# A change to a kernel

A Trainium2 kernel in raw Bass. Each change is traced through the code before it is run; then its result is given, and at the end why.

## The inputs

From the reference program:

~~~python
kernel_name = 'mk_conv_seq_d4_conv_nchw512_r2_53d69e'
~~~

The reference program's inputs, by name, type and shape:

~~~text
x: float32 [8, 256, 32, 32]
L0_conv_concepts: float32 [128, 32]
L0_conv_w_theta: float32 [32, 256]
L0_conv_w_phi: float32 [32, 256]
L0_conv_w_g: float32 [32, 256]
L0_conv_w_o: float32 [256, 32]
L0_conv_gamma_sa: float32 []
L0_conv_gamma_moca: float32 []
L1_conv_conv_w: float32 [10, 256]
L1_conv_conv_b: float32 [10]
L1_conv_lin1_w: float32 [40, 10]
L1_conv_lin2_w: float32 [10, 40]
L1_conv_gamma: float32 [1]
L2_conv_gn_scale: float32 [256]
L2_conv_gn_bias: float32 [256]
L2_conv_w_qkv: float32 [768, 256]
L2_conv_b_qkv: float32 [768]
L2_conv_w_proj: float32 [256, 256]
L2_conv_b_proj: float32 [256]
L3_conv_norm_w: float32 [256]
L3_conv_norm_b: float32 [256]
L3_conv_qkv_w: float32 [768, 256]
L3_conv_qkv_b: float32 [768]
L3_conv_proj_w: float32 [256, 256]
L3_conv_proj_b: float32 [256]
~~~

## The kernel

This version passes the check below. Parts that the changes do not touch are left out, as marked.

~~~python
from contextlib import ExitStack
import concourse.bass as bass
from concourse import mybir
B, C, N, P = 8, 256, 1024, 128
CT = C // P
HALF = 512
MT = N // P
D = 32
# ... lines 9 to 15 stand in the diff
NORM_PARTS = 4
NHEAD = C // D
EPS = 1e-5
QK_COLS = CT * 2 * 2 * P
V_COLS = CT * C
P_COLS = CT * C
W3_COLS = CT * 3 * C
class Tally:
    def __init__(self):
        self.base, self.k = 0, 0
    def add(self, n=1):
        self.k += n
        return self.base + self.k
# ... lines 29 to 35 stand in the diff
    def leave(self, turns):
        assert self.k == self.per
        self.base, self.k = self.start + turns * self.per, 0
def wait(eng, sem, value):
    if isinstance(value, int) and value <= 0:
        return
    eng.wait_ge(sem, value)
def wait_apart(eng, sem, value, passed):
    if isinstance(value, int) and value <= 0:
        return
    eng.wait_ge(sem, value)
    if not isinstance(value, int):
        eng.sem_inc(passed, 1)
DVE_COST = {"v": 7, "post": 6, "stats": 25, "gn": 6, "qk": 15, "max": 6}
def window_jobs(post=False, prep=False, nxt=True, gn=False):
    jobs = [[] for _ in range(STEPS)]
# ... lines 52 to 63 left out
    if nxt:
        tiles = [("max", h, t, half) for h in range(H) for t in range(MT) for half in range(2)]
        load = [sum(DVE_COST[j[0]] for j in step) + 9 * (s % MT in range(1, 1 + NORM_PARTS))
                for s, step in enumerate(jobs)]
        steps = range(2, STEPS - 1)
# ... lines 69 to 76 left out
def program(nc, x, w_l0, w_o, concepts, concepts_t, gammas, conv_w, conv_wt, conv_b, lin1_t, lin2_t,
            qk_pack, v_pack, p_pack, w3_pack, b3_row, p3_pack, consts, out):
    f32, f32r = mybir.dt.float32, mybir.dt.float32r
    ALU, ACT, AX = mybir.AluOpType, mybir.ActivationFunctionType, mybir.AxisListType
    x_d = x.rearrange("b (t p) n -> b p t n", p=P)
    out_d = out.rearrange("b (t p) n -> b p t n", p=P)
    ctx = ExitStack()
    with ctx:
        def sb(name, shape, dt=f32):
            return ctx.enter_context(nc.sbuf_tensor(name, shape, dt))
        def sem(name):
            return ctx.enter_context(nc.semaphore(name))
        X = sb("X", [P, B, CT, N])
        QS = [sb(f"QS{i}", [3 * D + 2, H, N], f32r) for i in range(2)]
        KS = [sb(f"KS{i}", [3 * D + 2, H, N], f32r) for i in range(2)]
        HI = sb("HI", [P, 2, N], f32r)
        LO = sb("LO", [P, 2, N], f32r)
        VT = [sb(f"VT{i}", [P, MT, P]) for i in range(2)]
        PR = sb("PR", [P, 4, 2 * HALF])
        ACC = sb("ACC", [P, 2, 2 * HALF])
        OHU = [sb(f"OHU{i}", [P, 2, HALF]) for i in range(2)]
        OH = [[OHU[i][:, h, :] for h in range(2)] for i in range(2)]
        RC = sb("RC", [P, HALF])
# ... lines 100 to 103 left out
        ONES = sb("ONES", [P, P])
        XIN, XRES, XN = X[:, 0], X[:, 1], X[:, 2]
        WREG = X[:, 3].rearrange("p t n -> p (t n)")
        WREG2 = X[:, 4].rearrange("p t n -> p (t n)")
        WREG3 = X[:, 6].rearrange("p t n -> p (t n)")
# ... lines 109 to 113 left out
        WV_ALL = WREG[:, 1152:1152 + V_COLS + C]
        WV = WV_ALL[:, 0:V_COLS].rearrange("p (t c) -> p t c", t=CT)
        BV = WV_ALL[:, V_COLS:V_COLS + C]
        WP_ALL = WREG2[:, 0:P_COLS + CT]
        WP = WP_ALL[:, 0:P_COLS].rearrange("p (t c) -> p t c", t=CT)
        BP = WP_ALL[:, P_COLS:P_COLS + CT]
        P3_ALL = WREG2[:, 1024:1024 + P_COLS + 3 * CT]
        WP3 = P3_ALL[:, 0:P_COLS].rearrange("p (t c) -> p t c", t=CT)
        BP3 = P3_ALL[:, P_COLS:P_COLS + CT]
        GNS3 = P3_ALL[:, P_COLS + CT:P_COLS + 2 * CT]
# ... lines 124 to 130 stand in the diff
        VC = [HI[:, 1, C * n:C * n + C].bitcast(f32) for n in range(4)]
        S3 = [sb(f"S3{n}", [P, NHEAD, NHEAD]) for n in range(2)]
        M3 = sb("M3", [P, NHEAD])
        R3 = sb("R3", [P, 2, NHEAD])
        O3 = [LO[:, 1, C * n:C * n + C].bitcast(f32) for n in range(2)]
# ... lines 136 to 147 left out
        CST = sb("CST", [P, 3 * P + H])
        IDENT, GROUP, BLOCK, BMASK = (CST[:, 0:P], CST[:, P:2 * P], CST[:, 2 * P:3 * P], CST[:, 3 * P:3 * P + H])
        WL0 = sb("WL0", [P, CT, 3 * D])
        WO = sb("WO", [P, H, C])
# ... lines 152 to 154 left out
        CW = sb("CW", [P, C])
        CW3 = sb("CW3", [P, C])
# ... lines 157 to 164 left out
        E = PR[:, 0:2, :].rearrange("p a (j q) -> p (a j) q", q=P)
        PT = PR[:, 2:4, :].rearrange("p a (j q) -> p (a j) q", q=HALF)
# ... lines 167 to 174 left out
        NRM = PR[:, 0, :]
        NRI = PR[:, 1, :]
        PRB = PR[:, 2, :]
        PSM = sb("PSM", [P, 2])
        POOLED = sb("POOLED", [P, 1])
        PM = sb("PM", [P, H])
# ... lines 181 to 190 stand in the diff
        scaled = sem("scaled")
        ring_full = sem("ring_full")
        ring_free = sem("ring_free")
        dve_step = sem("dve_step")
        stage_ready = sem("stage_ready")
# ... lines 196 to 198 left out
        rows_in = sem("rows_in")
        st_full = sem("st_full")
        exp_done = sem("exp_done")
        pool_used = sem("pool_used")
        av_done = sem("av_done")
# ... lines 204 to 208 left out
        pe_ready = sem("pe_ready")
# ... lines 210 to 221 left out
        passed = sem("passed")
        y_out = sem("y_out")
        w3_in = sem("w3_in")
        qkv3 = sem("qkv3")
        copied3 = sem("copied3")
        k_used3 = sem("k_used3")
        s_ready3 = sem("s_ready3")
        e_done3 = sem("e_done3")
        p_ready3 = sem("p_ready3")
        pv_done3 = sem("pv_done3")
# ... lines 232 to 234 left out
        block = ctx.enter_context(nc.Block())
        def iteration(i, window, tallies, turns=None):
            u = 2 * i + 2
            last = isinstance(i, int) and i == B - 1
            first = isinstance(i, int) and i == 0
            window(u, 0, window_jobs(post=not first, prep=not last, gn=not last), i)
# ... lines 241 to 244 left out
            for t in range(MT):
                slot(b, t)
        @block.sync
        def _(sp):
            def load(dst, src, s):
# ... lines 250 to 256 stand in the diff
                        load(QS[par][D * j:D * j + D, h, :].bitcast(f32), q[rows, 0, :].bitcast(f32), stk[h])
                        load(KS[par][D * j:D * j + D, h, :].bitcast(f32), k[rows, 1, :].bitcast(f32), stk[h])
            def rows(u, par):
                for h in range(H):
                    wait(sp, negmax_ready, H * u + h + 1)
                    for r, src in ((3 * D, NMH), (3 * D + 1, NML)):
                        load(QS[par][r:r + 1, h, :].rearrange("o (p t) -> o p t", t=MT).bitcast(f32),
                             src[:, h, :].bitcast(f32), rows_in)
            load(CST[:, :], consts, w_in)
            load(WL0[:, :, :], w_l0.rearrange("(t p) o -> p t o", p=P), w_in)
            for b in range(H):
                load(X[:, b], x_d[b], x_in[0])
            load(GAM[:, :], gammas.broadcast_to([P, 3]), w_in)
            load(CON[:, :], concepts, w_in)
            sp.wait_ge(zeroed, 1)
            load(CWT[:, :, 0:K], conv_wt.rearrange("(t p) o -> p t o", p=P), w_in)
            load(L2T[:, 0:K], lin2_t, w_in)
            for j in range(H):
                load(WO[D * j:D * j + D, j, :], w_o, w_in)
                load(CONT[D * j:D * j + D, j, :], concepts_t, w_in)
                load(CW[D * j:D * j + K, :], conv_w, w_in)
                load(CB[D * j:D * j + K, :], conv_b, w_in)
                load(L1T[D * j:D * j + K, :], lin1_t, w_in)
            for b in range(H, B):
                load(X[:, b], x_d[b], x_in[1])
# ... lines 282 to 285 left out
            for g in range(2):
                sp.wait_ge(x_final, g + 1)
                for b in range(H * g, H * g + H):
                    load(out_d[b], X[:, b], x_out)
            sp.wait_ge(x_out, 16 * B)
            load(XIN, out_d[0], xin_in)
            load(WQK_ALL, qk_pack, wqk_in)
            load(WV_ALL, v_pack, wv_in)
            stacks(2, 0)
# ... lines 295 to 301 stand in the diff
                first, last = isinstance(i, int) and i == 0, isinstance(i, int) and i == B - 1
                if not last:
                    wait_apart(sp, xn_ready, CT * (i + 1), passed)
                    load(XIN, out_d[i + 1] if isinstance(i, int) else out_d[bass.ds(i + 1, 1)][0], xin_in)
                stacks(u + 1, 1)
                if not first:
                    wait_apart(sp, y_ready, i, passed)
                    load(out_d[i - 1] if isinstance(i, int) else out_d[bass.ds(i - 1, 1)][0], XRES, y_out)
# ... lines 310 to 312 left out
                wait_apart(sp, y_out, 16 * i, passed)
                load(XRES, out_d[i] if isinstance(i, int) else out_d[bass.ds(i, 1)][0], xres_in)
# ... lines 315 to 317 left out
            with sp.Fori(1, B - 1) as i:
                sp_iteration(i)
            sp_iteration(B - 1)
            sp.wait_ge(xn_ready, CT * B)
            load(XIN, out_d[0], xin_in)
            sp.wait_ge(y_ready, B)
            load(out_d[B - 1], XRES, y_out)
            sp.wait_ge(y_out, 16 * B)
            load(XRES, out_d[0], xres_in)
            def sp_batch(b):
                wait_apart(sp, xn_ready, CT * (B + b + 1), passed)
                load(XIN, out_d[b + 1] if isinstance(b, int) else out_d[bass.ds(b + 1, 1)][0], xin_in)
            def sp_store(b):
                wait_apart(sp, y_ready, B + b + 1, passed)
                load(out_d[b] if isinstance(b, int) else out_d[bass.ds(b, 1)][0], XRES, y_out)
                wait_apart(sp, y_out, 16 * (B + b + 1), passed)
# ... lines 334 to 341 stand in the diff
            sp.wait_ge(y_out, 16 * 2 * B)
        @block.tensor
        def _(pe):
            ring = Tally()
# ... lines 346 to 352 stand in the diff
            def qk_l0(g, which, half):
                dst = bank()
                for t in range(CT):
                    for j in range(H):
                        last = mm(dst[D * j:D * j + D, :], WL0[:, t, D * which:D * which + D],
                                  X[:, H * g + j, t, HALF * half:HALF * half + HALF],
                                  start=(t == 0), stop=(t == CT - 1))
                last.then_inc(ring_full, 1)
            def v_l0(g, part):
                dst = bank()
                for m in range(4):
                    mt = 4 * part + m
                    for j in range(H):
                        for t in range(CT):
                            last = mm(dst[:, P * m + D * j:P * m + D * j + D],
                                      X[:, H * g + j, t, P * mt:P * mt + P], WL0[:, t, 2 * D:3 * D],
                                      start=(t == 0), stop=(t == CT - 1))
                last.then_inc(ring_full, 1)
            def max_scores(u, par, h, t, half):
                if t == 0 and half == 0:
# ... lines 373 to 395 stand in the diff
                              start=(mt == 0), stop=(mt == MT - 1))
                if mt in POOL_TILES:
                    last.then_inc(av_done, 1)
            def sums(u, s):
                half, mt = s // MT, s % MT
                if mt not in POOL_TILES:
                    for h in range(H):
                        last = mm(SUM[D * h:D * h + D, :], ONES[:, 0:D],
                                  PR[:, (2 * s + h // 2) % 4, HALF * (h % 2):HALF * (h % 2) + HALF],
                                  start=(mt == FIRST_SUMMED), stop=False)
                    last.then_inc(av_done, 1)
                if mt == MT - 1:
                    wait(pe, pool_used, 2 * POOL_SUMS * (2 * u + half + 1))
                    for h in range(H):
                        last = mm(SUM[D * h:D * h + D, :], ONES[:, 0:D],
                                  ACC[:, h // 2, HALF * (h % 2):HALF * (h % 2) + HALF], start=False, stop=True)
                    last.then_inc(half_done, 1)
            def v_product(u, part, batch, unit):
                dst = bank()
                if part == 0:
                    pe.wait_ge(wv_in, 16)
                for m in range(4):
                    mt = 4 * part + m
                    for t in range(CT):
                        last = mm(dst[:, P * m:P * m + P], XN[:, t, P * mt:P * mt + P],
                                  WV[:, t, P * unit:P * unit + P], start=(t == 0), stop=(t == CT - 1))
                last.then_inc(ring_full, 1)
            def qk_product(which, half, batch, unit):
                dst = bank()
# ... lines 425 to 431 left out
            def group_sums(k, batch):
                dst = bank()
                wait(pe, gn_ready, 2 * batch + k + 1)
                mm(dst[:, 0:CT], GROUP, MV[:, :, 0] if k == 0 else S2[:, :],
                   start=True, stop=True).then_inc(ring_full, 1)
            def output_product(o, half, batch):
                dst = bank()
# ... lines 439 to 441 left out
                for t in range(CT):
                    last = mm(dst, WP[:, t, P * o:P * o + P], OH[t][half],
                              start=(t == 0), stop=(t == CT - 1))
                last.then_inc(ring_full, 1)
            def window(u, par, jobs, i, trail=True):
                def run(todo):
                    for job in todo:
                        if job[0] == "max":
                            max_scores(u + 1, 1 - par, *job[1:])
                        elif job[0] == "v" and i is None:
                            v_l0(1, job[1])
                        elif job[0] == "v":
                            v_product(u + 1, job[1], i + par, 1 - par)
                        elif job[0] == "qk":
                            qk_product(*job[1:], i + 1, par)
                        elif job[0] == "gn":
                            group_sums(job[1], i + 1)
# ... lines 459 to 472 stand in the diff
                    elif trail:
                        sums(u - 1, STEPS - 1)
                    run(jobs[s][3:])
            pe.wait_ge(scaled, 1)
# ... lines 477 to 492 left out
            values(1, 1, STEPS - 1)
            sums(1, STEPS - 1)
            pe.wait_ge(norm_done, 4 * NORM_PARTS)
            for g in range(2):
                pe.wait_ge(pe_ready, pe_need.add())
                for half in range(2):
                    cols = slice(HALF * half, HALF * half + HALF)
# ... lines 500 to 509 left out
                    pe.wait_ge(pe_ready, pe_need.add())
                    for n in range(4):
                        dst = bank()
# ... lines 513 to 516 left out
                    dst = bank()
# ... lines 518 to 520 left out
                pe.wait_ge(pe_ready, pe_need.add())
# ... lines 522 to 527 left out
                for half in range(2):
                    cols = slice(HALF * half, HALF * half + HALF)
                    dst = bank()
# ... lines 531 to 535 left out
                pe.wait_ge(pe_ready, pe_need.add())
# ... lines 537 to 539 left out
                pe.wait_ge(pe_ready, pe_need.add())
                mm(bank()[0:4 * K, 0:H], L1T[:, :], PM[:, :], start=True, stop=True).then_inc(ring_full, 1)
                all_read()
                dst = bank()
                for j in range(H):
                    last = mm(dst[D * j:D * j + D, 0:1], L2T[:, :], HID[:, j:j + 1], start=True, stop=True)
                last.then_inc(ring_full, 1)
                pe.wait_ge(pe_ready, pe_need.add())
                for j in range(H):
                    for t in range(CT):
                        for half in range(2):
                            mm(bank(), CW3[D * j:D * j + D, P * t:P * t + P],
                               PRB[D * j:D * j + D, HALF * half:HALF * half + HALF],
# ... lines 553 to 562 left out
                    for half in range(2):
                        max_scores(2, 0, h, t, half)
            for which in range(2):
                for half in range(2):
                    qk_product(which, half, 0, 1)
# ... lines 568 to 577 stand in the diff
            for o in range(CT):
                for half in range(2):
                    output_product(o, half, B - 1)
            def project3(half):
                for o in range(CT):
                    dst = bank()
                    for t in range(CT):
                        last = mm(dst, WP3[:, t, P * o:P * o + P], OT[:, t, HALF * half:HALF * half + HALF],
                                  start=(t == 0), stop=(t == CT - 1))
                    last.then_inc(ring_full, 1)
            def transpose3(n):
                wait(pe, o_ready3, n + 1)
                wait(pe, ot_done3, n - 1)
                at = n if isinstance(n, int) else tile_at[0]
                dst, src = (AV, SUM)[at % 2], O3[at % 2]
                for t in range(CT):
                    last = nc.tensor.transpose(dst[:, P * t:P * t + P], src[:, P * t:P * t + P], IDENT)
                last.then_inc(tr_done3, 1)
            tile_at = [0]
            def slot(b, t):
                n = MT * b + t
                first = isinstance(b, int) and b == 0
                if t == 0:
# ... lines 601 to 610 stand in the diff
                    project3((t // 4 + 1) % 2)
                if not (first and t < 3):
                    tile_at[0] = (t - 3) % MT
                    transpose3(n - 3)
# ... lines 615 to 628 stand in the diff
            pe.wait_ge(ot_done3, MT * B)
            project3(1)
        @block.scalar
        def _(act):
            cs = Tally()
            def keep_half(u, par, half):
                wait(act, half_done, 2 * u + half + 1)
                wait(act, norm_done, NORM_PARTS * (2 * u + half))
                nc.scalar.activation(RC[:, :], SUM[:, :], ACT.Copy).then_inc(half_kept, 1)
# ... lines 638 to 650 stand in the diff
                        keep_half(u - 1, 1 - par, 1)
                    if s == MT:
                        keep_half(u, par, 0)
            act.wait_ge(cs_ready, cs.add())
            nc.scalar.activation(RWS[:, :], RW[:, :], ACT.Sqrt).then_inc(act_done, 1)
# ... lines 656 to 658 left out
            for g in range(2):
                for half in range(2):
                    act.wait_ge(cs_ready, cs.add())
                    nc.scalar.activation(E, E, ACT.Exp).then_inc(act_done, 1)
                act.wait_ge(cs_ready, cs.add())
                nc.scalar.activation(NRM, NRM, ACT.Sqrt).then_inc(act_done, 1)
                act.wait_ge(cs_ready, cs.add())
# ... lines 666 to 677 left out
            def exp3(n, at):
                wait(act, s_ready3, n + 1)
                nc.scalar.activation(S3[at % 2][:, :, :], S3[at % 2][:, :, :], ACT.Exp,
                                     scale=float(D) ** -0.5).then_inc(e_done3, 1)
            def keep3(n, at):
                wait(act, tr_done3, n + 1)
                nc.scalar.activation(OT[:, :, P * at:P * at + P],
                                     (AV, SUM)[at % 2][:, 0:C].rearrange("p (t q) -> p t q", t=CT),
                                     ACT.Copy).then_inc(ot_done3, 1)
            def slot(b, t):
                n = MT * b + t
                first = isinstance(b, int) and b == 0
                wait(act, qkv3, n + 1)
# ... lines 691 to 697 stand in the diff
                    keep3(n - 3, (t - 3) % MT)
                if t == MT - 1 and not (isinstance(b, int) and b == B - 1):
                    apply3(B + b + 1)
            apply3(B)
            tile_slots(0, slot)
# ... lines 703 to 709 left out
        def _(pool):
            gn = Tally()
            def norm_factors(batch, scale, bias):
                wait(pool, var_ready, batch + 1)
                def link(ins):
                    ins.then_inc(pool_gn, 1)
                    wait_apart(pool, pool_gn, gn.add(), passed)
                link(nc.gpsimd.tensor_tensor(RSTD[:, :], VE[:, :], MHALF[:, :], ALU.pow))
                link(nc.gpsimd.tensor_tensor(GA[:, :], RSTD[:, :], scale, ALU.mult))
                link(nc.gpsimd.tensor_tensor(GT[:, :], MG[:, :], GA[:, :], ALU.mult))
                link(nc.gpsimd.tensor_tensor(GB[:, :], bias, GT[:, :], ALU.subtract))
            def norm_apply(batch):
                pool.wait_ge(wqk_in, 16)
                norm_factors(batch, GNS, GNB)
                for t in range(CT):
                    nc.gpsimd.tensor_scalar(XN[:, t], XIN[:, t], GA[:, t:t + 1], GB[:, t:t + 1],
                                            ALU.mult, ALU.add).then_inc(xn_ready, 1)
            def window(u, par, jobs, i):
                for s in range(STEPS):
                    half, mt = s // MT, s % MT
# ... lines 730 to 736 stand in the diff
                            else:
                                wait_apart(pool, pool_used, 2 * POOL_SUMS * (2 * u + half) + 2 * (rank - 2)
                                           + pair + 1, passed)
                                so_far = ACC[:, pair, :]
                            nc.gpsimd.tensor_tensor(ACC[:, pair, :], so_far, PR[:, (2 * s + pair) % 4, :],
                                                    ALU.add).then_inc(pool_used, 1)
# ... lines 743 to 755 left out
            def products(n, at):
                wait(pool, p_ready3, n + 1)
                wait(pool, copied3, 2 * n + 2)
                wait(pool, o_ready3, n - 1)
                nc.gpsimd.tensor_tensor(
                    PV[at % 2].rearrange("p (h d g) -> p h d g", h=NHEAD, d=D),
                    S3[at % 2][:, :, :].unsqueeze(2).broadcast_to([P, NHEAD, D, NHEAD]),
                    VC[at % 4].rearrange("p (g d) -> p d g", d=D).unsqueeze(1).broadcast_to(
                        [P, NHEAD, D, NHEAD]), ALU.mult).then_inc(pv_done3, 1)
# ... lines 765 to 770 left out
            pool.wait_ge(w3_in, 16 * 3)
# ... lines 772 to 780 left out
        def _(dve):
            ring = Tally()
            steps = Tally()
            acts = Tally()
            def link(ins, alone=False):
                ins.then_inc(dve_step, 1)
                if alone:
                    wait_apart(dve, dve_step, steps.add(), passed)
                else:
                    dve.wait_ge(dve_step, steps.add())
            def bank():
                wait(dve, ring_full, ring.add())
                return RING[:, ring.slot(), :]
            def own():
                dve.wait_ge(ring_free, ring.now())
            def split_qk(bias, which, half, u, done):
# ... lines 797 to 802 left out
                nc.vector.scalar_tensor_tensor(out=LO[:, which, cols], in0=src, scalar=bias,
                                               in1=HI[:, which, cols].bitcast(f32), op0=ALU.add,
                                               op1=ALU.subtract).then_inc(ring_free, 1)
                if done:
                    own()
                    dve.sem_inc(stage_ready, 1)
            def keep_v(u, par, part, bias):
                src = bank()
                wait(dve, half_done, 2 * (u - 1))
                nc.vector.tensor_tensor(VT[par][:, 4 * part:4 * part + 4, :],
                                        src.rearrange("p (m c) -> p m c", c=P),
                                        bias.unsqueeze(1).broadcast_to([P, 4, P]),
                                        ALU.add).then_inc(ring_free, 1)
                own()
                dve.sem_inc(v_ready, 1)
            def row_max(u, par, h, t, half):
                nc.vector.tensor_reduce(out=MX[:, h, t, half:half + 1], in_=bank(), op=ALU.max,
                                        axis=AX.X).then_inc(ring_free, 1)
                if t == MT - 1 and half == 1:
                    own()
                    if h == 0:
                        wait(dve, rows_in, 2 * H * 16 * u)
# ... lines 825 to 827 left out
                    nc.vector.tensor_tensor(NML[:, h, :], NM[:, h, :], NMH[:, h, :].bitcast(f32),
                                            ALU.subtract).then_inc(negmax_ready, 1)
            def normalise(u, par, half, part):
# ... lines 831 to 835 left out
                nc.vector.tensor_tensor(OH[par][half][:, cols], OH[par][half][:, cols], RC[:, cols],
                                        ALU.mult).then_inc(norm_done, 1)
            def statistics(batch):
# ... lines 839 to 845 left out
                dve.sem_inc(gn_ready, 1)
            def group_stats(k, batch):
                src = bank()
                if k == 0:
                    nc.vector.tensor_copy(MG[:, :], src[:, 0:CT]).then_inc(ring_free, 1)
# ... lines 851 to 854 left out
                    dve.sem_inc(gn_ready, 1)
                else:
                    nc.vector.tensor_scalar(VE[:, :], src[:, 0:CT], EPS, None, ALU.add).then_inc(ring_free, 1)
                    own()
                    dve.sem_inc(var_ready, 1)
            def residual(o, half, batch, bias):
# ... lines 861 to 864 left out
                nc.vector.scalar_tensor_tensor(out=XRES[:, o, cols], in0=src, scalar=bias[:, o:o + 1],
                                               in1=XRES[:, o, cols], op0=ALU.add,
                                               op1=ALU.add).then_inc(ring_free, 1)
                if o == CT - 1 and half == 1:
                    own()
                    dve.sem_inc(y_ready, 1)
# ... lines 871 to 905 left out
            dve.sem_inc(zeroed, 1)
# ... lines 907 to 910 left out
            dve.sem_inc(scaled, 1)
            link(nc.vector.tensor_reduce(out=RW[:, :], in_=CW3[:, :], op=ALU.add, axis=AX.X))
            dve.sem_inc(cs_ready, 1)
            dve.wait_ge(act_done, acts.add())
# ... lines 915 to 931 left out
            def reread(dst, src):
                link(nc.vector.transpose(dst.rearrange("p (a c) -> p a c", c=D),
                                         src.rearrange("p (l a) -> p a l", a=D)))
                dve.sem_inc(pe_ready, 1)
            def add_to_x(g, half, gamma):
                for j in range(H):
                    for t in range(CT):
                        xs = X[:, H * g + j, t, HALF * half:HALF * half + HALF]
                        nc.vector.scalar_tensor_tensor(out=xs, in0=bank(), scalar=gamma, in1=xs,
                                                       op0=ALU.mult, op1=ALU.add).then_inc(ring_free, 1)
            for g in range(2):
                reread(LAT1, OHU[g][:, :, :].rearrange("p h q -> p (h q)"))
                for half in range(2):
                    cols = slice(HALF * half, HALF * half + HALF)
                    add_to_x(g, half, GAM[:, 0:1])
                    nc.vector.tensor_copy(ENC, bank()).then_inc(ring_free, 1)
                    for n in range(4):
                        src = bank().rearrange("p (j q) -> p j q", q=P)
                        link(nc.vector.tensor_reduce(out=CM4[:, n, :], in_=src, op=ALU.max, axis=AX.X))
                        nc.vector.tensor_tensor(E[:, H * n:H * n + H, :], src,
                                                CM4[:, n, :].unsqueeze(2).broadcast_to([P, H, P]),
                                                ALU.subtract).then_inc(ring_free, 1)
                    own()
                    dve.sem_inc(cs_ready, 1)
                    dve.wait_ge(act_done, acts.add())
# ... lines 957 to 960 left out
                    dve.sem_inc(pe_ready, 1)
                    for n in range(4):
                        nc.vector.tensor_copy(PT[:, :, P * n:P * n + P],
                                              bank().rearrange("p (j q) -> p j q", q=P)).then_inc(ring_free, 1)
                    nc.vector.tensor_copy(LATC[:, cols], bank()).then_inc(ring_free, 1)
# ... lines 966 to 969 left out
                for half in range(2):
                    cols = slice(HALF * half, HALF * half + HALF)
                    nc.vector.tensor_scalar(OM[:, cols], bank(), CB[:, :], None, ALU.add).then_inc(ring_free, 1)
                    own()
                    link(nc.vector.tensor_tensor(SQ[:, cols], OM[:, cols], OM[:, cols], ALU.mult))
                dve.sem_inc(pe_ready, 1)
                for half in range(2):
                    nc.vector.tensor_copy(NRM[:, HALF * half:HALF * half + HALF], bank()).then_inc(ring_free, 1)
                own()
                dve.sem_inc(cs_ready, 1)
                dve.wait_ge(act_done, acts.add())
# ... lines 981 to 985 left out
                dve.sem_inc(pe_ready, 1)
                nc.vector.tensor_scalar(HID[:, :], bank()[0:4 * K, 0:H], 0.0, None,
                                        ALU.max).then_inc(ring_free, 1)
                nc.vector.tensor_copy(ZE[:, :], bank()[:, 0:1]).then_inc(ring_free, 1)
                own()
                dve.sem_inc(cs_ready, 1)
                dve.wait_ge(act_done, acts.add())
                link(nc.vector.tensor_tensor(RG[:, :], ZE[:, :], GAM[:, 2:3], ALU.mult))
                link(nc.vector.tensor_scalar(CW3[:, :], CW[:, :], RG[:, :], None, ALU.mult))
                dve.sem_inc(pe_ready, 1)
                for j in range(H):
                    for t in range(CT):
                        for half in range(2):
                            xs = X[:, H * g + j, t, HALF * half:HALF * half + HALF]
                            nc.vector.tensor_tensor(xs, bank(), xs, ALU.add).then_inc(ring_free, 1)
                own()
                dve.sem_inc(x_final, 1)
# ... lines 1003 to 1016 left out
                        row_max(2, 0, h, t, half)
            for which in range(2):
                for half in range(2):
                    split_qk(BQK[:, 1, which:which + 1], which, half, 3, (which, half) == (1, 1))
# ... lines 1021 to 1027 stand in the diff
                ring.leave(TURNS)
                steps.leave(TURNS)
            iteration(B - 1, window, None)
            for part in range(NORM_PARTS):
                normalise(2 * B + 1, 1, 1, part)
# ... lines 1033 to 1065 stand in the diff
                nc.vector.tensor_reduce(out=O3[at % 2],
                                        in_=PV[at % 2].rearrange("p (c g) -> p c g", g=NHEAD),
                                        op=ALU.add, axis=AX.X).then_inc(o_ready3, 1)
# ... lines 1069 to 1077 stand in the diff
                    for o in range(CT):
                        residual(o, 1, B + b - 1, BP3)
                if t == 7:
                    for o in range(CT):
                        residual(o, 0, B + b, BP3)
                if t == 4 and not last:
                    statistics(B + b + 1)
# ... lines 1085 to 1103 stand in the diff
                residual(o, 1, 2 * B - 1, BP3)
def kernel(**inputs):
    import numpy as np
    import concourse.bacc as bacc
    from concourse.bass_utils import run_bass_kernel_spmd
# ... lines 1109 to 1111 left out
    def rows(w):
        return w.T.reshape(CT, P, C).transpose(1, 0, 2)
    def packs(wq, wk, wv, wp, bq, bk, bv, bp, scale, bias):
        qk = np.stack([rows(wq).reshape(P, CT, 2, P), rows(wk).reshape(P, CT, 2, P)], axis=3)
        bqk = np.stack([column(bq), column(bk)], axis=2)
        return (np.concatenate([qk.reshape(P, -1), bqk.reshape(P, -1), column(scale), column(bias)], axis=1),
                np.concatenate([rows(wv).reshape(P, -1), np.broadcast_to(bv[None], (P, C))], axis=1),
                np.concatenate([rows(wp).reshape(P, -1), column(bp)], axis=1))
    w2 = a["L2_conv_w_qkv"].reshape(C // D, 3, D, C)
    b2 = a["L2_conv_b_qkv"].reshape(C // D, 3, D)
    p2 = packs(*(w2[:, n].reshape(C, C) for n in range(3)), a["L2_conv_w_proj"],
               *(b2[:, n].reshape(C) for n in range(3)), a["L2_conv_b_proj"],
# ... lines 1124 to 1126 left out
    consts = np.concatenate([eye, np.kron(np.eye(P // 8), np.full((8, 8), 0.125)), block, block[:, ::D]],
                            axis=1).astype(np.float32)
    arrays = {
        "x": a["x"].reshape(B, C, N),
# ... lines 1131 to 1160 left out
~~~

## The check

Each version is built for the chip and then run in the instruction-level simulator with its race detector on. The run must end, and the outputs must be finite and agree with the reference within bounds. A version can fail by a data race, a semaphore race, a deadlock, NaN or inf, wrong values, a read of memory that it has not written, or a refusal by the build. The simulator fills memory that was never written with NaN and refuses most reads of bytes that still belong to an earlier tile.

## Change 1, to the kernel above

~~~diff
--- before.py
+++ after.py
@@ -9,7 +9,8 @@
 H = P // D
 K = 10
 STEPS = 2 * MT
-PAIRS = 2 * STEPS
+EXPS = H * STEPS
+BANKS = 3
 POOL_TILES = (0, 1, 3, 5)
 POOL_SUMS = len(POOL_TILES) - 1
 FIRST_SUMMED = 2
@@ -29,7 +30,7 @@
     def now(self):
         return self.base + self.k
     def slot(self):
-        return (self.k - 1) % 2
+        return (self.k - 1) % BANKS
     def enter(self, turn, per):
         self.start, self.per = self.base + self.k, per
         self.base, self.k = self.start + turn * per, 0
@@ -124,7 +125,10 @@
         GNB3 = P3_ALL[:, P_COLS + 2 * CT:P_COLS + 3 * CT]
         W3_ALL = WREG3[:, 0:W3_COLS]
         W3 = W3_ALL.rearrange("p (t c) -> p t c", t=CT)
-        B3 = X[0:1, 7].rearrange("p t n -> p (t n)")[:, 0:3 * C]
+        TWO = slice(3 * D, 3 * D + 2)
+        B3 = X[TWO, 7].rearrange("p t n -> p (t n)")[:, 0:3 * C]
+        B3N = QS[0][TWO, 1, 0:3 * C]
+        B3S = QS[0][TWO, 0, 0:3 * C]
         PQ = X[:, 5].rearrange("p t n -> p (t n)")
         PV = [PR[:, 2 * n:2 * n + 2, :].rearrange("p a q -> p (a q)") for n in range(2)]
         QC = [HI[:, 0, C * n:C * n + C].bitcast(f32) for n in range(2)]
@@ -181,10 +185,11 @@
         HID = sb("HID", [4 * K, H])
         ZE = sb("ZE", [P, 1])
         RG = sb("RG", [P, 1])
-        ST = ctx.enter_context(nc.psum_tensor("ST", [P, 2, 2 * HALF], f32))
-        RING = ctx.enter_context(nc.psum_tensor("RING", [P, 2, HALF], f32))
+        ST = ctx.enter_context(nc.psum_tensor("ST", [P, BANKS, HALF], f32))
+        RING = ctx.enter_context(nc.psum_tensor("RING", [P, BANKS, HALF], f32))
         AV = ctx.enter_context(nc.psum_tensor("AV", [P, HALF], f32))
         SUM = ctx.enter_context(nc.psum_tensor("SUM", [P, HALF], f32))
+        V3 = [ST[:, 2, C * n:C * n + C] for n in range(2)]
         x_in = [sem(f"x_in{b}") for b in range(2)]
         w_in = sem("w_in")
         zeroed = sem("zeroed")
@@ -250,7 +255,7 @@
                 sp.dma_start(dst, src).then_inc(s, 16)
             def stacks(u, par):
                 wait_apart(sp, stage_ready, u + 1, passed)
-                wait(sp, st_full, PAIRS * (u - 1))
+                wait(sp, st_full, EXPS * (u - 1))
                 for h in range(H):
                     rows = slice(D * h, D * h + D)
                     for j, (q, k) in enumerate(((HI, HI), (LO, HI), (HI, LO))):
@@ -295,7 +300,7 @@
             load(WP_ALL, p_pack, wp_in)
             load(P3_ALL, p3_pack, w3_in)
             load(W3_ALL, w3_pack, w3_in)
-            load(B3, b3_row, w3_in)
+            load(B3, b3_row.broadcast_to([2, 3 * C]), w3_in)
             rows(2, 0)
             def sp_iteration(i):
                 u = 2 * i + 2
@@ -334,8 +339,8 @@
                 load(XRES, out_d[b + 1] if isinstance(b, int) else out_d[bass.ds(b + 1, 1)][0], xres_in)
             sp_batch(0)
             with sp.Fori(1, B - 1) as b:
+                sp_batch(b)
                 sp_store(b - 1)
-                sp_batch(b)
             sp_store(B - 2)
             sp.wait_ge(y_ready, 2 * B)
             load(out_d[B - 1], XRES, y_out)
@@ -346,7 +351,7 @@
             pe_need = Tally()
             mm = nc.tensor.matmul
             def bank():
-                wait(pe, ring_free, ring.add() - 2)
+                wait(pe, ring_free, ring.add() - BANKS)
                 return RING[:, ring.slot(), :]
             def all_read():
                 wait(pe, ring_free, ring.now())
@@ -373,23 +378,23 @@
                     wait(pe, stk[h], 96 * (u + 1))
                 mm(bank(), QS[par][0:3 * D, h, t:N:MT], KS[par][0:3 * D, h, HALF * half:HALF * half + HALF],
                    start=True, stop=True).then_inc(ring_full, 1)
-            def scores(u, par, s, pair):
+            def scores(u, par, s, heads):
                 half, mt = s // MT, s % MT
-                if s == 0 and pair == 0:
-                    wait(pe, rows_in, 2 * H * 16 * (u + 1))
-                wait(pe, exp_done, PAIRS * u + 2 * s + pair - 1)
-                for h in range(2):
-                    head = 2 * pair + h
-                    last = mm(ST[:, pair, HALF * h:HALF * h + HALF],
-                              KS[par][:, head, P * mt:P * mt + P],
-                              QS[par][:, head, HALF * half:HALF * half + HALF], start=True, stop=True)
-                last.then_inc(st_full, 1)
+                for h in heads:
+                    if s == 0 and h == 0:
+                        wait(pe, rows_in, 2 * H * 16 * (u + 1))
+                        wait(pe, exp_done, EXPS * u)
+                    else:
+                        wait(pe, exp_done, EXPS * u + H * s + h + 1 - BANKS)
+                    mm(ST[:, (H * s + h) % BANKS, :], KS[par][:, h, P * mt:P * mt + P],
+                       QS[par][:, h, HALF * half:HALF * half + HALF],
+                       start=True, stop=True).then_inc(st_full, 1)
             def values(u, par, s):
                 half, mt = s // MT, s % MT
                 if mt == 0:
                     wait(pe, half_kept, 2 * (2 * u + half))
                     wait(pe, v_ready, 2 * (u + 1))
-                wait(pe, exp_done, PAIRS * u + 2 * s + 2)
+                wait(pe, exp_done, EXPS * u + H * s + H)
                 for h in range(H):
                     last = mm(AV[D * h:D * h + D, :], VT[par][:, mt, D * h:D * h + D],
                               PR[:, (2 * s + h // 2) % 4, HALF * (h % 2):HALF * (h % 2) + HALF],
@@ -459,14 +464,15 @@
                         elif job[0] == "post":
                             output_product(*job[1:], i - 1)
                 for s in range(STEPS):
-                    scores(u, par, s, 0)
+                    scores(u, par, s, (0,))
                     run(jobs[s][0:1])
-                    scores(u, par, s, 1)
+                    scores(u, par, s, (1, 2))
                     run(jobs[s][1:2])
                     if s:
                         values(u, par, s - 1)
                     elif trail:
                         values(u - 1, 1 - par, STEPS - 1)
+                    scores(u, par, s, (3,))
                     run(jobs[s][2:3])
                     if s:
                         sums(u, s - 1)
@@ -568,10 +574,11 @@
             window(2, 0, window_jobs(prep=True, gn=True), 0, trail=False)
             window(3, 1, window_jobs(prep=True), 0)
             with pe.Fori(1, B - 1) as i:
-                assert ring.now() % 2 == 0
                 ring.enter(i - 1, RING_PER)
+                all_read()
                 iteration(i, window, None)
                 ring.leave(TURNS)
+            all_read()
             iteration(B - 1, window, None)
             values(2 * B + 1, 1, STEPS - 1)
             sums(2 * B + 1, STEPS - 1)
@@ -601,10 +608,10 @@
                     wait(pe, xn_ready, CT * (B + b + 1))
                 wait(pe, copied3, 2 * (n - 1))
                 wait(pe, k_used3, n - 1)
-                for c0, c1, dst in ((0, 2 * C, ST[:, t % 2, 0:HALF]), (2 * C, 3 * C, ST[:, t % 2, HALF:HALF + C])):
+                for c0, c1, dst in ((0, 2 * C, ST[:, t % 2, :]), (2 * C, 3 * C, V3[t % 2])):
                     for ct in range(CT):
                         mm(dst, XN[:, ct, P * t:P * t + P], W3[:, ct, c0:c1], start=(ct == 0), stop=False)
-                    last = mm(dst, ONES[0:1, :], B3[:, c0:c1], start=False, stop=True)
+                    last = mm(dst, KS[0][TWO, 0, 0:P], B3S[:, c0:c1], start=False, stop=True)
                 last.then_inc(qkv3, 1)
                 if not (first and t < 4) and t % 4 == 3:
                     wait(pe, ot_done3, n - 3)
@@ -615,14 +622,16 @@
                 if t in (5, 6) and not (isinstance(b, int) and b == B - 1):
                     group_sums(t - 5, B + b + 1)
             pe.wait_ge(w3_in, 16 * 3)
+            pe.wait_ge(pe_ready, pe_need.add())
             for k in range(2):
                 group_sums(k, B)
             tile_slots(0, slot)
             with pe.Fori(1, B - 1) as b:
-                assert ring.now() % 2 == 0
                 ring.enter(b - 1, 6)
+                all_read()
                 tile_slots(b, slot)
                 ring.leave(TURNS)
+            all_read()
             tile_slots(B - 1, slot)
             for n in range(MT * B - 3, MT * B):
                 transpose3(n)
@@ -638,13 +647,16 @@
                 nc.scalar.activation(OH[par][half], AV[:, :], ACT.Copy).then_inc(half_kept, 1)
             def window(u, par, jobs, i, trail=True):
                 for s in range(STEPS):
-                    for pair in range(2):
-                        wait(act, st_full, PAIRS * u + 2 * s + pair + 1)
-                        wait(act, av_done, STEPS * u + s - 1)
-                        if (s - 2) % MT in POOL_TILES:
-                            wait(act, pool_used, 2 * POOL_SUMS * (2 * u + (s - 2) // MT)
-                                 + 2 * max(POOL_TILES.index((s - 2) % MT) - 1, 0) + pair + 1)
-                        nc.scalar.activation(PR[:, (2 * s + pair) % 4, :], ST[:, pair, :], ACT.Exp,
+                    for h in range(H):
+                        pair, one = h // 2, h % 2
+                        wait(act, st_full, EXPS * u + H * s + h + 1)
+                        if one == 0:
+                            wait(act, av_done, STEPS * u + s - 1)
+                            if (s - 2) % MT in POOL_TILES:
+                                wait(act, pool_used, 2 * POOL_SUMS * (2 * u + (s - 2) // MT)
+                                     + 2 * max(POOL_TILES.index((s - 2) % MT) - 1, 0) + pair + 1)
+                        nc.scalar.activation(PR[:, (2 * s + pair) % 4, HALF * one:HALF * one + HALF],
+                                             ST[:, (H * s + h) % BANKS, :], ACT.Exp,
                                              scale=1.0 if i is None else float(D) ** -0.5
                                              ).then_inc(exp_done, 1)
                     if s == 0 and trail:
@@ -691,7 +703,7 @@
                 wait(act, k_used3, n - 1)
                 nc.scalar.activation(QC[t % 2], ST[:, t % 2, 0:C], ACT.Copy).then_inc(copied3, 1)
                 wait(act, pv_done3, n - 3)
-                nc.scalar.activation(VC[t % 4], ST[:, t % 2, HALF:HALF + C], ACT.Copy).then_inc(copied3, 1)
+                nc.scalar.activation(VC[t % 4], V3[t % 2], ACT.Copy).then_inc(copied3, 1)
                 if not (first and t < 1):
                     exp3(n - 1, (t - 1) % MT)
                 if not (first and t < 3):
@@ -730,7 +742,7 @@
                     if mt in POOL_TILES[1:]:
                         rank = POOL_TILES.index(mt)
                         for pair in range(2):
-                            wait_apart(pool, exp_done, PAIRS * u + 2 * s + pair + 1, passed)
+                            wait_apart(pool, exp_done, EXPS * u + H * s + 2 * pair + 2, passed)
                             if rank == 1:
                                 wait_apart(pool, half_done, 2 * u + half, passed)
                                 so_far = PR[:, (2 * (s - 1) + pair) % 4, :]
@@ -1021,7 +1033,6 @@
             window(2, 0, window_jobs(prep=True, gn=True), 0, trail=False)
             window(3, 1, window_jobs(prep=True), 0)
             with dve.Fori(1, B - 1) as i:
-                assert ring.now() % 2 == 0
                 ring.enter(i - 1, RING_PER)
                 steps.enter(i - 1, 8 + 16 + 4 * NORM_PARTS + 6)
                 iteration(i, window, None)
@@ -1033,33 +1044,42 @@
             for o in range(CT):
                 for half in range(2):
                     residual(o, half, B - 1, BP)
-            def scores3(n, t):
-                wait(dve, copied3, 2 * n + 1)
+            def step(ins):
+                ins.then_inc(dve_step, 1)
+                return steps.add()
+            def scores3(n, t, prior):
                 grid = [P, NHEAD, NHEAD, D]
-                ins = nc.vector.tensor_tensor(
-                    PQ.rearrange("p (h g d) -> p h g d", h=NHEAD, g=NHEAD),
-                    ST[:, t % 2, C:2 * C].rearrange("p (g d) -> p g d", d=D).unsqueeze(1).broadcast_to(grid),
-                    QC[t % 2].rearrange("p (h d) -> p h d", d=D).unsqueeze(2).broadcast_to(grid),
-                    ALU.mult)
-                ins.then_inc(k_used3, 1)
-                wait(dve, k_used3, n + 1)
-                wait(dve, pv_done3, n - 1)
-                link(nc.vector.tensor_reduce(out=S3[t % 2][:, :, :],
-                                             in_=PQ.rearrange("p (h g d) -> p h g d", h=NHEAD, g=NHEAD),
-                                             op=ALU.add, axis=AX.X))
-                link(nc.vector.tensor_reduce(out=M3[:, :], in_=S3[t % 2][:, :, :], op=ALU.max, axis=AX.X))
-                nc.vector.tensor_tensor(S3[t % 2][:, :, :], S3[t % 2][:, :, :],
-                                        M3[:, :].unsqueeze(2).broadcast_to([P, NHEAD, NHEAD]),
-                                        ALU.subtract).then_inc(s_ready3, 1)
-                wait(dve, s_ready3, n + 1)
-            def probabilities3(n, at):
-                wait(dve, e_done3, n + 1)
-                link(nc.vector.tensor_reduce(out=R3[:, 0, :], in_=S3[at % 2][:, :, :], op=ALU.add, axis=AX.X))
-                link(nc.vector.reciprocal(R3[:, 1, :], R3[:, 0, :]))
-                nc.vector.tensor_tensor(S3[at % 2][:, :, :], S3[at % 2][:, :, :],
-                                        R3[:, 1, :].unsqueeze(2).broadcast_to([P, NHEAD, NHEAD]),
-                                        ALU.mult).then_inc(p_ready3, 1)
-                wait(dve, p_ready3, n + 1)
+                if n is not None:
+                    S = S3[t % 2][:, :, :]
+                    products = PQ.rearrange("p (h g d) -> p h g d", h=NHEAD, g=NHEAD)
+                    wait(dve, copied3, 2 * n + 1)
+                    nc.vector.tensor_tensor(
+                        products,
+                        ST[:, t % 2, C:2 * C].rearrange("p (g d) -> p g d", d=D).unsqueeze(1).broadcast_to(grid),
+                        QC[t % 2].rearrange("p (h d) -> p h d", d=D).unsqueeze(2).broadcast_to(grid),
+                        ALU.mult).then_inc(k_used3, 1)
+                if prior is not None:
+                    E3 = S3[(t - 1) % 2][:, :, :]
+                    wait(dve, e_done3, prior + 1)
+                    summed = step(nc.vector.tensor_reduce(out=R3[:, 0, :], in_=E3, op=ALU.add, axis=AX.X))
+                if n is not None:
+                    wait(dve, k_used3, n + 1)
+                    wait(dve, pv_done3, n - 1)
+                    scored = step(nc.vector.tensor_reduce(out=S, in_=products, op=ALU.add, axis=AX.X))
+                if prior is not None:
+                    wait(dve, dve_step, summed)
+                    inverted = step(nc.vector.reciprocal(R3[:, 1, :], R3[:, 0, :]))
+                if n is not None:
+                    wait(dve, dve_step, scored)
+                    largest = step(nc.vector.tensor_reduce(out=M3[:, :], in_=S, op=ALU.max, axis=AX.X))
+                if prior is not None:
+                    wait(dve, dve_step, inverted)
+                    nc.vector.tensor_tensor(E3, E3, R3[:, 1, :].unsqueeze(2).broadcast_to([P, NHEAD, NHEAD]),
+                                            ALU.mult).then_inc(p_ready3, 1)
+                if n is not None:
+                    wait(dve, dve_step, largest)
+                    nc.vector.tensor_tensor(S, S, M3[:, :].unsqueeze(2).broadcast_to([P, NHEAD, NHEAD]),
+                                            ALU.subtract).then_inc(s_ready3, 1)
             def outputs3(n, at):
                 wait(dve, pv_done3, n + 1)
                 wait(dve, tr_done3, n - 1)
@@ -1069,9 +1089,7 @@
             def slot(b, t):
                 n = MT * b + t
                 first, last = isinstance(b, int) and b == 0, isinstance(b, int) and b == B - 1
-                scores3(n, t)
-                if not (first and t < 1):
-                    probabilities3(n - 1, (t - 1) % MT)
+                scores3(n, t, None if first and t < 1 else n - 1)
                 if not (first and t < 2):
                     outputs3(n - 2, (t - 2) % MT)
                 if t == 3 and not first:
@@ -1085,19 +1103,23 @@
                 if t in (5, 6) and not last:
                     group_stats(t - 5, B + b + 1)
             dve.wait_ge(w3_in, 16 * 3)
+            link(nc.vector.tensor_scalar(B3N, B3, -1.0, None, ALU.mult))
+            link(nc.vector.scalar_tensor_tensor(out=B3S, in0=B3N.bitcast(f32),
+                                                scalar=IDENT[TWO, 3 * D + 1:3 * D + 2],
+                                                in1=B3, op0=ALU.mult, op1=ALU.add))
+            dve.sem_inc(pe_ready, 1)
             statistics(B)
             for k in range(2):
                 group_stats(k, B)
             tile_slots(0, slot)
             with dve.Fori(1, B - 1) as b:
-                assert ring.now() % 2 == 0
                 ring.enter(b - 1, 6)
                 steps.enter(b - 1, 16 + 16 + 6)
                 tile_slots(b, slot)
                 ring.leave(TURNS)
                 steps.leave(TURNS)
             tile_slots(B - 1, slot)
-            probabilities3(MT * B - 1, MT - 1)
+            scores3(None, MT, MT * B - 1)
             for n in range(MT * B - 2, MT * B):
                 outputs3(n, n % MT)
             for o in range(CT):
~~~

### Trace

1. Hunks in order.
 - Constants: `PAIRS` becomes `EXPS = H * STEPS` = 4·16 = 64; `BANKS = 3`; `slot()` is taken modulo 3.
 - Bias views: `B3` moves to partitions 96-97 of `X[:, 7]`; new views `B3N` and `B3S` lie in `QS[0]` rows 96-97.
 - PSUM: `ST` is [P,3,512], `RING` is [P,3,512]; `V3` is two 256-column halves of `ST` bank 2.
 - SP: the `stacks` count, the broadcast bias load, and `sp_batch(b)` before `sp_store(b - 1)`.
 - PE: ring depth 3, per-head `scores`, `all_read()` around loops, new tile-slot destinations, bias matmul through `KS[0]` and `B3S`, one `pe_ready` wait.
 - ACT: exp per head; V copied from `V3`.
 - Pool: the `exp_done` count.
 - DVE: asserts removed, `scores3` interleaved with the former probabilities, bias split added.

2. PSUM space. `ST` takes 3 banks, `RING` 3, `AV` 1, `SUM` 1: 8 of 8 banks of 2 KiB. It fits exactly. SBUF gains no tensor in the printed lines.

3. Ring of three. PE waits for `ring.add() - BANKS`, so the fourth use of the ring waits for its first release. Does a loop shift the slots? `enter` and `leave` both set k to 0, so the slot restarts at 0 on PE and DVE alike. `all_read()` after `enter`, and again after the loop, makes every earlier bank free before slot 0 is reused. The tile loop uses 4+2 = 6 banks per turn. The wait at the turn's end needs DVE slot 7's `residual(o, 0, B + b, BP3)`, whose printed predecessors need `tr_done3` only up to tile n-4, already transposed in PE slot n-1. No cycle follows.

4. `scores`. At u=2, s=0: h=0 waits for `exp_done` 128; h=1 and h=2 wait for 127 and 128, already met; h=3 waits for 129, the exp of h=0, and writes bank 0 again. At s=1, h=0 waits for 130 and uses bank 1, last filled at s=0, h=1. At s=15, h=3 the index is 63, bank 0, last filled by index 60, and the wait is for 128+61, the exp of 60. The next window restarts at bank 0 and waits for all 64. Sound.

5. The exps and their readers. ACT waits for `EXPS*u + H*s + h + 1`. The `av_done` and `pool_used` waits stand at the first head of each pair, which precedes the second on ACT's FIFO queue. `values` waits for all four heads, Pool for `2*pair + 2`. Can PE block before releasing ACT? At step s, ACT needs `av_done` up to step s-2, which PE issued in its step s-1. Closed. `stacks` waits for `64*(u-1)`, the same point as before.

6. SP order. `sp_batch(1)` waits for `xn_ready` CT·(B+2), produced by `apply3(B + 1)` at ACT slot (0,7). `sp_store(0)` waits for the residual at DVE slot (1,3). The batch load has the earlier condition, and `statistics` at (1,4) wants it. The residual at (1,7) comes after the reload that follows (1,3). No cycle.

7. Bias split. `B3N` = -B3 rounded to f32r. Row 96 has scalar `IDENT[96,97]` = 0, giving B3 rounded; row 97 has 1, giving B3 minus its rounded value. Both operands of the matmul start at partition 96, K = 2. The `KS` rows multiply the negated maxima in `scores`, so they should hold ones; the filling lines are left out. Is `QS[0]` still being read? DVE first consumed the last `output_product` banks, which PE issued after all scores, and PE matmuls complete in program order. `link` orders both writes before `dve.sem_inc(pe_ready, 1)`, and PE waits on it. Sound on the printed lines.

8. DVE interleaving. There are four `step` increments per slot, so 8 slots make 32, plus 6: the `16 + 16 + 6` still holds. RAW pairs are waited: summed→reciprocal, scored→max, inverted→multiply, largest→subtract. `M3` reuse: the subtract's `s_ready3` leads to `exp3` and to `e_done3`, awaited in the next slot before the next max. `R3[:, 1]` reuse: slot n+1 waits for `pv_done3` n, hence for products of n-1, which awaited that multiply's `p_ready3`. `PQ` is rewritten only after `scored` was awaited. The removed waits have replacements.

9. Tile slots, `ST` banks 0 and 1. Tile n overwrites bank t%2 of tile n-2; `copied3 >= 2*(n-1)` and `k_used3 >= n-1` cover Q, K and V of n-2. DVE reads K only after `copied3` 2n+1, so ACT's Q read is over. Those two banks are kept apart.

10. Bank 2. `V3 = [ST[:, 2, C * n:C * n + C] for n in range(2)]` puts both tiles' V in one bank, columns 0-255 and 256-511, all partitions. Formerly `ST[:, t % 2, HALF:HALF + C]` gave each parity its own bank. Take n=1: PE waits for `copied3 >= 0` and `k_used3 >= 0`, both skipped by `wait`. PE then writes `V3[1]` after its Q/K matmuls. ACT slot 0, released by `qkv3` 1, copies Q and then reads `V3[0]`. Nothing orders that read before PE's write. For n=5: PE needs `copied3 >= 8`, tiles 0-3; ACT's copy of tile 4 from `V3[0]` raises it to 10 and is not awaited, while PE writes `V3[1]`.

11. Could another chain close it? In slot n-1 PE's later work is `transpose3(n-4)`, waiting for `o_ready3` n-3 and `ot_done3` n-5; `keep3` of tile n-6 belongs to ACT slot n-3. `project3` waits for `ot_done3` n-4 in slot n-1, which needs `keep3(n-5)` in ACT slot n-2. `group_sums` waits for statistics, unrelated to `copied3`. The waits reach tile n-2 only. The Trainium skill's PSUM page says a TensorE write and a ScalarE read in the same bank and quadrant collide even on disjoint columns, and that a guard must be by bank. Separate columns do not save this access.

12. Weighing. The counts, ring, bias and DVE order close. The unordered PE write and ACT read of `ST` bank 2 exists from tile 1 on; whether the two meet in time depends on how far the Q/K matmuls outlast ACT's copies, but no semaphore prevents it. A race detector working by bank should report it; one working only by bytes would see disjoint columns. The forecast is a data race through the PSUM bank conflict, with a real chance of passing.

Verdict before the run: it fails with a data race (chance of passing: 40 in 100).

### Result

The version failed with a data race.

~~~text
PsumBankConflict: PSUM bank conflict (core 0): Activation READ(ST) and the earlier PE WRITE(ST) both use PSUM bank 2, partitions 0-31, and nothing orders them: the earlier instruction is PE instruction #5115 and engine Activation is only synchronized with PE instructions through #5110.
Prior Instruction I-5198 :  PE Matmult out=[dt.float32@ST_set+1280:[[1536, 128], [1, 256]]] in=[dt.float32@X_set+13568:[[16384, 128], [1, 256]], dt.float32@X_set+5248:[[16384, 128], [1, 128]]] start_tensor_calc=False stop_tensor_calc=False tile_size=(128, 128) tile_position=(0, 0) 
Current Instruction I-7508 : ACT Activation out=[dt.float32@HI_set+1024:[[2048, 128], [1, 256]]] in=[dt.float32@ST_set+1024:[[1536, 128], [1, 256]], 0, 1, 0] func=ActivationFunctionType.Copy  update:S[copied3]++1
~~~

## Trying a fix

Step 10 already found this: the matmul at `ST_set+1280` writes tile 1's `V3[1]`, while the `Activation` at `ST_set+1024` copies tile 0's `V3[0]`, both in bank 2. PE must await `copied3` at `2 * n` before each V product; only those products need it.

~~~diff
--- before.py
+++ after.py
@@ -610,4 +610,6 @@
                 wait(pe, k_used3, n - 1)
                 for c0, c1, dst in ((0, 2 * C, ST[:, t % 2, :]), (2 * C, 3 * C, V3[t % 2])):
+                    if c0:
+                        wait(pe, copied3, 2 * n)
                     for ct in range(CT):
                         mm(dst, XN[:, ct, P * t:P * t + P], W3[:, ct, c0:c1], start=(ct == 0), stop=False)
~~~

Each tile adds two to `copied3`, so `2 * n` covers the V copy of tile n-1 before PE enters bank 2; ACT's next read already waits for `qkv3`. No cycle appears: that copy needs `pv_done3` n-4, which `transpose3(n - 4)` already implied. PSUM space is unchanged. The next `copied3` increment follows this tile's `qkv3`, hence the wait. A fault further on, in the bias split, the DVE interleaving or left-out lines, remains possible. Chance of passing: 78 in 100.

The patched version passed the check.

The pass confirms that the wait orders ACT's V copy before the next V product, so the patch cures the fault; the patched version was not run on a chip. It gives up the overlap of those two and keeps the whole change. "PE must await" is too strong: separate banks per parity, as before the change, need no such wait, and at `t == 0` of a later batch `xn_ready` already orders the pair. Only the new wait differs between the two runs; the second run checks the version as a whole and proves no other hunk alone.

## Why change 1 failed

The deciding rule is in the Trainium skill's PSUM page: a TensorE write and a ScalarE access to one bank and quadrant at the same time collide, even on disjoint columns. Before the change, `ST[:, t % 2, HALF:HALF + C]` gave each parity its own bank, so the same PE waits were enough. On a chip the harm comes when the accesses overlap: the page measured an error and wrong read data. This kernel on a chip: not run.

The trace in hindsight. The forecast was right, and step 10 decided it.

One claim is too wide. Step 11's "The waits reach tile n-2 only" and step 12's "from tile 1 on" leave out t=0 of a later batch. There PE also waits for `xn_ready`, which by step 6 comes from `apply3` at the end of ACT slot t=7, after ACT's copy of tile n-1's V, so that one tile per batch is ordered; the body of `apply3` is left out, so this rests on its placement in ACT's slot. Step 11's "unrelated to `copied3`" is also loose: DVE reaches `statistics` only after that slot's `scores3`, which waits for `copied3`, though this does not reach tile n-1. Neither slip touches the pair at n=1.

Step 12's doubt whether the detector works by bank or by bytes is settled: by bank.

Step 7 rested on unseen lines for the ones in `KS[0]` rows 96 and 97. The patched version keeps that bias path, so the simulator accepts it. The first run named no second fault, and the patched version's pass showed none hidden behind the first.

To carry over. When a change packs two alternating PSUM buffers into one bank on the same quadrants, check that the producer's wait covers the other buffer's reader as well, since a guard written for the same-parity tile leaves a TensorE write and a ScalarE read colliding by bank even on disjoint columns.
